# A change to a kernel

A Trainium2 kernel in raw Bass. Each change is traced through the code before it is run; then its result is given, and at the end why.

## The inputs

The reference program's inputs, by name, type and shape:

~~~text
L0_attn_hidden_states: float32 [4, 256, 512]
L0_attn_w_q: float32 [512, 4096]
L0_attn_w_k: float32 [512, 1024]
L0_attn_w_v: float32 [512, 1024]
L0_attn_w_o: float32 [4096, 512]
L0_attn_w_lq: float32 [512, 128]
L0_attn_w_lk: float32 [128, 4096]
L0_attn_w_lv: float32 [512, 4096]
L0_attn_w_lo: float32 [4096, 512]
L0_ffn_w12: float32 [1024, 512]
L0_ffn_b12: float32 [1024]
L0_ffn_w3: float32 [512, 512]
L0_ffn_b3: float32 [512]
L1_attn_qkv_w: float32 [512, 1536]
L1_attn_qkv_b: float32 [1536]
L1_attn_out_w: float32 [512, 512]
L1_attn_out_b: float32 [512]
L1_ffn_U1: float32 [512, 128]
L1_ffn_V1: float32 [128, 2752]
L1_ffn_U2: float32 [1376, 128]
L1_ffn_V2: float32 [128, 512]
L1_ffn_b1: float32 [2752]
L1_ffn_b2: float32 [512]
~~~

## The kernel

This version passes the check below. Parts that the changes do not touch are left out, as marked.

~~~python
from contextlib import ExitStack
import numpy as np
import concourse.bass as bass
from concourse import mybir
F32 = mybir.dt.float32
F32R = mybir.dt.float32r
ALU = mybir.AluOpType
ACT = mybir.ActivationFunctionType
P = 128
BATCH, SEQ, DIM = 4, 256, 512
TOKENS = BATCH * SEQ
TILES = TOKENS // P
KC = DIM // P
CH = 512
HI, LO = 0, 1
# ... lines 16 to 18 left out
GH = HEADS0 // KVH
G_CHUNKS = 19
# ... lines 21 to 35 left out
F0_CHUNKS = (KC * 2 * M0 * P + M0 * DIM) // CH
F1_COLS = KC * P + 2 * M1 * P + M1 * P + DIM
# ... lines 38 to 42 left out
GR1, HG1 = 4, 8
A1_CHUNKS = (KC * 3 * DIM + KC * DIM) // CH
LAST = [0, 3, 6, 9, 1, 4, 7, 10, 2, 5, 8]
# ... lines 46 to 53 left out
T_ID = 0
T_MH = T_ID + P
T_HEAD = T_MH + 2
T_FIRST = T_HEAD + 2
# ... lines 58 to 60 left out
T_SIN = T_COS + 2 * SEQ
T_R1 = T_SIN + 2 * SEQ
T_ALL = T_R1 + 4 * 2 * D1
# ... lines 64 to 66 left out
RAW = 4
def constants():
# ... lines 69 to 71 left out
    for at, value in ((T_M0, 1e30), (T_M1, 66504.0)):
# ... lines 73 to 75 left out
    ang = np.outer(np.arange(SEQ, dtype=np.float32), inv).astype(np.float32)
    cos = np.concatenate([np.cos(ang), np.cos(ang)], 1).T
    sin = np.concatenate([-np.sin(ang), np.sin(ang)], 1).T
    scale = np.float32(-1.0 / np.sqrt(HD))
    t[:, T_COS:T_COS + SEQ] = cos * scale
    t[:, T_COS + SEQ:T_COS + 2 * SEQ] = cos
    t[:, T_SIN:T_SIN + SEQ] = sin * scale
    t[:, T_SIN + SEQ:T_SIN + 2 * SEQ] = sin
    half = D1 // 2
    inv = (1.0 / np.float32(10000.0) ** (np.arange(0, half, dtype=np.float32) / np.float32(half))).astype(np.float32)
    ang = (np.arange(SEQ, dtype=np.float32)[:, None] * inv[None, :]).astype(np.float32)
# ... lines 87 to 89 left out
    t[:, T_HEAD:T_HEAD + 2] = np.arange(P)[:, None] // D1 % 2 == np.arange(2)[None, :]
    t[:, T_MH:T_MH + 2] = -0.5
    return t
def program(nc, x_in, w_in, table_in, bias_in, rows_in, out):
    ctx = ExitStack()
    with ctx:
        def sem(name):
            return ctx.enter_context(nc.semaphore(name))
        def sb(scope, name, shape, dt=F32):
            return scope.enter_context(nc.sbuf_tensor(name, shape, dt))
        x = sb(ctx, "x", [P, TILES, DIM])
        table = sb(ctx, "table", [P, T_ALL])
        biases = sb(ctx, "biases", [P, B_ALL])
        row = sb(ctx, "row", [P, DIM])
# ... lines 104 to 113 left out
        W = [sb(ctx, f"W{i}", [P, G_CHUNKS * CH], F32R) for i in (HI, LO)]
        xnA = [sb(ctx, f"xnA{i}", [P, KC, CH], F32R) for i in (HI, LO)]
        pz = [W[i][:, A1_CHUNKS * CH:(A1_CHUNKS + 2) * CH].rearrange("p (s n) -> p s n", s=2)
              for i in (HI, LO)]
        with ExitStack() as a:
# ... lines 119 to 122 left out
            with ExitStack() as s:
                qk = [sb(s, f"qk{i}", [P, 6, SEQ], F32R) for i in (HI, LO)]
                lvv = sb(s, "lvv", [P, 2, LVW])
                pt0 = sb(s, "pt0", [P, 2, 3 * P])
                oT0 = [sb(s, f"oT0_{i}", [P, 4, SEQ], F32R) for i in (HI, LO)]
                lqT = [sb(s, f"lqT{i}", [P, TOKENS], F32R) for i in (HI, LO)]
                s0 = sb(s, "s0", [P, 4, 3 * P])
                normed = sb(s, "normed", [P, 4, DIM])
            with ExitStack() as s:
                WF1 = [sb(s, f"WF1_{i}", [P, F1_CHUNKS * CH], F32R) for i in (HI, LO)]
                h1 = [sb(s, f"h1_{i}", [P, 2, CH], F32R) for i in (HI, LO)]
                b_qk = sb(s, "b_qk", [P, 2 * DIM])
        with ExitStack() as a:
            kT = sb(a, "kT", [P, 2, SEQ])
            qz = sb(a, "qz", [P, 2, 2, SEQ])
            vz = sb(a, "vz", [P, 2, 2, 2, P])
            pt1 = sb(a, "pt1", [P, 4, 3 * P])
            oT1 = [sb(a, f"oT1_{i}", [P, 6, SEQ], F32R) for i in (HI, LO)]
            qk1 = sb(a, "qkB", [P, 2, 2, 2 * DIM])
            v1 = sb(a, "v1", [P, 2, DIM])
# ... lines 143 to 146 left out
            b_val = sb(a, "b_val", [P, DIM])
        bank = [ctx.enter_context(nc.psum_tensor(f"bank{i}", [P, CH], F32)) for i in range(8)]
        ident = table[:, T_ID:T_ID + P]
# ... lines 150 to 162 left out
        class Stream:
# ... lines 164 to 166 left out
            def __init__(self, n, turns=1):
                self.n, self.turns, self.base, self.at = n, turns, Stream.done, []
                per = [len(range(s, n, RAW)) for s in range(RAW)]
                for j in range(n):
                    s = j % RAW
                    before = Stream.used[s] + j // RAW
                    if j >= RAW:
                        prev = Stream.done + j - RAW
                    elif turns > 1:
                        prev = Stream.done - n + max(range(s, n, RAW))
                        assert Stream.last[s] is not None and Stream.last[s] <= Stream.done
# ... lines 178 to 180 left out
                    self.at.append((s, before, per[s], prev))
# ... lines 182 to 186 left out
            def load(self, sp, j, source, g=None):
                s, before, per, prev = self.at[j]
                turn = 0 if g is None else g
                if prev is not None:
                    sp.wait_ge(w_split, prev + 1 + turn * self.n)
                sp.dma_start(raw[:, s, :], source).then_inc(raw_loaded[s], 16)
            def split_hi(self, act, j, dst, g=None):
                s, before, per, _ = self.at[j]
                turn = 0 if g is None else g
                act.wait_ge(raw_loaded[s], 16 * (before + 1) + turn * (16 * per))
                nc.scalar.copy(dst[HI], raw[:, s, :]).then_inc(w_hi, 1)
            def split_lo(self, dve, j, dst, g=None):
                s = self.at[j][0]
                turn = 0 if g is None else g
# ... lines 201 to 208 left out
            def ready(self, eng, j, g=None):
                turn = 0 if g is None else g
                eng.wait_ge(w_split, self.base + j + 1 + turn * self.n)
        def chunk(w, c):
            return [w[i][:, c * CH:(c + 1) * CH] for i in (HI, LO)]
# ... lines 214 to 220 left out
        st_f1b = Stream(F1_CHUNKS)
# ... lines 222 to 228 left out
        def at_least(eng, s, value):
            if not isinstance(value, int) or value > 0:
                eng.wait_ge(s, value)
# ... lines 232 to 241 left out
        def ln_apply(dve, n, slot, xt, to=None):
            dve.wait_ge(ln_rstd, n + 1)
            if to is None:
                at_least(dve, ln_turned, n - 1)
            nc.vector.tensor_scalar(work[:, slot, :] if to is None else to, xt, mean_var[:, slot, 0:1],
                                    rstd[:, slot:slot + 1], ALU.subtract, ALU.mult).then_inc(ln_xn, 1)
        def ln_power(pool, n, slot):
            pool.wait_ge(ln_var, n + 1)
            nc.gpsimd.tensor_tensor(rstd[:, slot:slot + 1], var_eps[:, slot:slot + 1],
                                    table[:, T_MH:T_MH + 1], ALU.pow).then_inc(ln_rstd, 1)
        def ln_turn(pe, n, slot, b, buffer=work, banks=1):
            pe.wait_ge(ln_xn, n + 1)
            at_least(pe, ln_done, n + 1 - banks)
            for c in range(KC):
                last = nc.tensor.transpose(bank[b][:, c * P:(c + 1) * P],
                                           buffer[:, slot, c * P:(c + 1) * P], ident)
# ... lines 258 to 289 left out
        class FFN:
# ... lines 291 to 317 left out
            def down(self, m):
                if self.layer == 0:
                    at = KC * 2 * M0 * P + m * DIM
                    return lambda i: self.w[i][:, at:at + DIM]
# ... lines 322 to 347 left out
            def ln_tiles(self, k, m):
                t, odd = (m - 4 * k) // 2, m % 2
                if t < 0 or odd or t >= (self.next_tiles if k else 4):
# ... lines 351 to 384 left out
            def tensor(self, pe):
# ... lines 386 to 393 left out
                for i in range(2 * M + self.lag):
# ... lines 395 to 406 left out
                    if i >= self.lag:
                        self.tensor_down(pe, *divmod(i - self.lag, M))
# ... lines 409 to 433 left out
            def tensor_out(self, pe, k, t):
# ... lines 435 to 439 left out
                at = F1_COLS - DIM
                product(bank[self.bank_of(self.o0 + o)][:, :],
                        lambda i: pz[i][:, k, t * P:(t + 1) * P],
                        lambda i: self.w[i][:, at:at + DIM]).then_inc(f_out, 1)
            def tensor_gate_up(self, pe, k, m):
                q = self.m0 + k * self.M + m
                for up in (0, 1):
# ... lines 447 to 455 left out
                    if self.first and q == self.m0 and up == 0:
                        for part in range(2):
                            pe.wait_ge(ln_done, self.ln0 + 2 * part + 2)
                            cols = slice(part * SEQ, (part + 1) * SEQ)
# ... lines 460 to 473 left out
            def tensor_down(self, pe, k, m):
# ... lines 475 to 477 left out
                if self.layer == 0:
                    if self.own and k == 0:
                        st_f0a.ready(pe, FIRST.index(2 * M0 + m))
                    if first and k == 0:
                        at_least(pe, x_written, self.x_before)
# ... lines 483 to 499 left out
            def scalar(self, act):
                M = self.M
                if self.first:
                    for t in range(4):
                        ln_hi_part(act, self.ln0 + t, LNB + t, xn_tile(t))
                        for st, j, dst in self.own[t:t + 1]:
                            st.split_hi(act, j, dst)
                    for st, j, dst in self.own[4:OWN_AHEAD]:
                        st.split_hi(act, j, dst)
                for i in range(2 * M + 1):
# ... lines 510 to 518 left out
                    for st, j, dst in self.splits(i, 0):
                        st.split_hi(act, j, dst)
                    if i < 2 * M:
                        act.wait_ge(f_ready, 2 * q + 1)
                        at_least(act, f_lo, q - 1)
# ... lines 524 to 529 left out
                    for st, j, dst in self.splits(i, 1):
                        st.split_hi(act, j, dst)
# ... lines 532 to 644 left out
        def lot(stream, w, columns):
            return [(stream, j, chunk(w, c)) for j, c in enumerate(columns)]
# ... lines 647 to 653 left out
        ffn0a = FFN(0, WF0, h0, 0, 4, 0, 0, True, lot(st_f0a, WF0, FIRST),
                    lot(st_lq, W, [C_WO + 3]) + lot(st_a0, W, BEFORE), None, lambda pe: a0_latent(pe, 0))
        ffn0b = FFN(0, W, h0, 16, 4, X2, 1, False, (), lot(st_f1a, WF1, range(F1_CHUNKS)),
                    (st_tail, len(TAIL) - 1), first_low_rank, lambda dve: ffn1a.vector_first(dve))
        ffn1a = FFN(1, WF1, h1, 24, 2, X3, 2, False, (), lot(st_a1, W, range(A1_CHUNKS)),
                    (st_f1a, F1_CHUNKS - 1))
        ffn1b = FFN(1, W, h1, 40, 0, X5, 4, False, (), (), (st_f1b, F1_CHUNKS - 1))
# ... lines 661 to 684 left out
        STEPS0 = BATCH * GH
        FILLS, ROPES = 9, 5
        AHEAD = 3
        class Step:
            def __init__(self, g, s):
                self.g, self.s = g, s
                self.batch, self.h = divmod(s, GH)
# ... lines 692 to 694 left out
                self.heads = not (self.last_group and s >= STEPS0)
                self.queries = not (self.last_group and s >= STEPS0 - 2)
                self.key = self.queries and self.h == GH - 2
                self.tokens = slice(self.batch % BATCH * SEQ, (self.batch % BATCH + 1) * SEQ)
                self.added = 1 + 2 * self.batch + g * (2 * BATCH)
# ... lines 700 to 705 left out
            def fill(self, what):
                i = 6 if what == "k" else (0, 5, 7, 8)[self.h] if what == "q" else 1 + what
                n = FILLS * self.batch + i + AHEAD
                return self.g * (BATCH * FILLS) + n, n % 2
            def rope(self, what):
                i = 2 if what == "k" else (0, 1, 3, 4)[self.h]
                n = ROPES * self.batch + i + AHEAD
                return self.g * (BATCH * ROPES) + n, n % 2
            def columns(self, what):
                return slice(SEQ, 2 * SEQ) if what == "k" else slice(0, 2 * SEQ)
# ... lines 716 to 731 left out
        def step_splits(st, late):
# ... lines 733 to 737 left out
            return [(stream, turn.index(c), chunk(W, c)) for c in chunks if c in turn]
# ... lines 739 to 745 left out
        def a0_latent(pe, i):
# ... lines 747 to 750 left out
            for c in range(KC):
                at = (C_WO + 3) * CH + c * P
                last = product(bank[LQB[i]][:, :], lambda p: W[p][:, at:at + P],
# ... lines 754 to 776 left out
        def a0_keys(pe, st):
            dst, to = a0_claim(pe, st, "k"), st.near(2)
            for c in range(KC):
                w = C_K * CH + c * P
                last = product(dst[:, SEQ:2 * SEQ], lambda p: W[p][:, w:w + P],
                               lambda p: xn(p, c, to.tokens), c == 0, c == KC - 1)
            last.then_inc(a_proj, 1)
        def a0_queries(pe, st):
            dst, to = a0_claim(pe, st, "q"), st.near(2)
            for c in range(KC):
                w = (C_Q + to.h) * CH + c * P
                product(dst[:, 0:SEQ], lambda p: W[p][:, w:w + P],
# ... lines 789 to 792 left out
            product(dst[:, SEQ:2 * SEQ], lambda p: W[p][:, w:w + P],
                    lambda p: lqT[p][:, to.tokens]).then_inc(a_proj, 1)
        def a0_values(pe, st, between):
            for i in range(4):
                if st.first and i == 2:
                    between()
                tt, half = divmod(i, 2)
                dst = a0_claim(pe, st, i)
                t = st.tokens.start + tt * P
                for c in range(KC):
                    w = C_LVV * CH + c * LVW + half * HALF
                    last = product(dst[:, 0:HALF], lambda p: xn(p, c, slice(t, t + P)),
                                   lambda p: W[p][:, w:w + HALF], c == 0, c == KC - 1)
# ... lines 806 to 809 left out
        def a0_tensor_step(pe, st, between):
# ... lines 811 to 821 left out
            def turn(k):
# ... lines 823 to 825 left out
                for blk in range(3):
                    last = nc.tensor.transpose(bank[PT][:, blk * P:(blk + 1) * P],
                                               s0[:, s, blk * P:(blk + 1) * P], ident)
                last.then_inc(a_turned, 1)
            def weigh(k):
                before = st.near(-1)
                n, _ = before.inst(k)
                col = before.h * P if k else GH * P
                if before.h == 0 and k == 0:
                    pe.wait_ge(a_proj_free, before.fill(3)[0] + 3)
                pe.wait_ge(a_pt, n + 2)
                pe.wait_ge(a_o_lo, n + 1)
                nc.tensor.matmul(bank[OB][:, 0:SEQ], lvv[:, 0, col:col + P], pt0[:, k, 0:2 * P],
                                 start=True, stop=False)
                nc.tensor.matmul(bank[OB][:, P:SEQ], lvv[:, 1, col:col + P], pt0[:, k, 2 * P:3 * P],
                                 start=False, stop=True).then_inc(a_pv, 1)
            def output(k):
# ... lines 843 to 849 left out
                for tt in range(2):
                    last = product(bank[OUTB[tt]][:, :], lambda p: oT0[p][:, s, tt * P:(tt + 1) * P],
                                   lambda p: W[p][:, w:w + CH], first, end)
# ... lines 853 to 857 left out
            if st.heads:
# ... lines 859 to 878 left out
            if st.h == 0 and st.heads:
# ... lines 880 to 927 left out
        def a0_scalar_step(act, st):
            before = st.near(-1)
            def exponentials(k):
                n, s = st.inst(k)
                act.wait_ge(a_min, n + 3)
                for qt, cols in ((0, slice(0, P)), (1, slice(P, 3 * P))):
                    last = nc.scalar.activation(s0[:, s, cols], s0[:, s, cols], ACT.Exp,
                                                bias=neg_max[:, s, qt:qt + 1], scale=-1.0,
                                                accum_out=row_sum[:, s, qt:qt + 1])
                last.then_inc(a_exp, 1)
            def turned_out(k):
                act.wait_ge(a_turned, before.inst(k)[0] + 1)
                nc.scalar.copy(pt0[:, k, :], bank[PT][:, 0:3 * P]).then_inc(a_pt, 1)
            def result_hi(k):
                n, s = before.inst(k)
                act.wait_ge(a_pv, n + 1)
                nc.scalar.copy(oT0[HI][:, s, :], bank[OB][:, 0:SEQ]).then_inc(a_o_hi, 1)
# ... lines 945 to 947 left out
            if before.queries:
                a0_rope_hi(act, before, "q")
            if st.heads:
# ... lines 951 to 953 left out
            if st.heads:
# ... lines 955 to 960 left out
            for stream, j, dst in step_splits(st, False):
                stream.split_hi(act, j, dst, turn_of)
# ... lines 963 to 968 left out
            for stream, j, dst in step_splits(st, True):
                stream.split_hi(act, j, dst, turn_of)
# ... lines 971 to 1010 left out
        def a0_cosine(dve, st, what):
# ... lines 1012 to 1016 left out
            nc.vector.tensor_tensor(work[:, 2 + s, cols], bank[fs][:, cols],
                                    table[:, T_COS + cols.start:T_COS + cols.stop],
# ... lines 1019 to 1026 left out
        def a0_vector_step(dve, st, between):
            before = st.near(-1)
            def minima(k):
# ... lines 1030 to 1033 left out
                nc.vector.tensor_tensor_reduce(s0[:, s, 0:P], score_columns(k, 0), table[:, T_M0:T_M0 + P],
                                               1.0, 3e38, ALU.add, ALU.min, neg_max[:, s, 0:1])
                nc.vector.tensor_tensor_reduce(s0[:, s, P:3 * P], score_columns(k, 1),
                                               table[:, T_M0 + P:T_M0 + 3 * P],
# ... lines 1038 to 1043 left out
            def result_lo(k):
                n, s = before.inst(k)
                dve.wait_ge(a_o_hi, n + 1)
                nc.vector.tensor_tensor(oT0[LO][:, s, :], bank[OB][:, 0:SEQ], oT0[HI][:, s, :].bitcast(F32),
                                        ALU.subtract).then_inc(a_o_lo, 1)
            def values(i):
                tt, half = divmod(i, 2)
# ... lines 1051 to 1055 left out
            if before.queries:
                a0_rotate(dve, before, "q")
            if st.heads:
# ... lines 1059 to 1066 left out
            if st.heads:
# ... lines 1068 to 1081 left out
            if st.h == 1 and not st.second:
                done = st.near(-2)
                for tt in range(2):
                    xt = x[:, 2 * (done.batch % BATCH) + tt, :]
                    dve.wait_ge(a_out, done.added + tt)
                    nc.vector.tensor_tensor(xt, xt, bank[OUTB[tt]][:, :], ALU.add).then_inc(a_added, 1)
            if st.h == 0 and st.heads:
# ... lines 1089 to 1109 left out
        def a0_sine(pool, st, what):
            n, s = st.rope(what)
            cols = st.columns(what)
            pool.wait_ge(a_swapped, n + 1)
            nc.gpsimd.tensor_tensor(work[:, s, cols], work[:, s, cols],
                                    table[:, T_SIN + cols.start:T_SIN + cols.stop],
                                    ALU.mult).then_inc(a_sin, 1)
        def a0_rope_lo(pool, st, what):
            n, s = st.rope(what)
            pool.wait_ge(a_rope_hi, n + 1)
            hi, lo = st.target(what)
            nc.gpsimd.tensor_tensor(lo, work[:, 2 + s, st.columns(what)], hi.bitcast(F32),
                                    ALU.subtract).then_inc(a_rope_lo, 1)
        def a0_gpsimd_step(pool, st):
            if st.near(-1).queries:
                a0_rope_lo(pool, st.near(-1), "q")
            if st.key:
                a0_sine(pool, st, "k")
            for k in range(2 if st.heads else 0):
                n, s = st.inst(k)
                pool.wait_ge(a_inv, n + 1)
                nc.gpsimd.tensor_tensor(s0[:, s, 0:P], s0[:, s, 0:P],
                                        inv_sum[:, s, 0:1].to_broadcast([P, P]), ALU.mult)
                nc.gpsimd.tensor_tensor(s0[:, s, P:3 * P], s0[:, s, P:3 * P],
                                        inv_sum[:, s, 1:2].to_broadcast([P, 2 * P]),
                                        ALU.mult).then_inc(a_norm, 1)
            if st.key:
                a0_rope_lo(pool, st, "k")
            if st.queries:
                a0_sine(pool, st, "q")
            for t in next_moments(st):
                ln_power(pool, 16 + t, t % 2)
        b_proj = sem("b_proj")
        b_biased = sem("b_biased")
        b_sin = sem("b_sin")
        b_cos = sem("b_cos")
        b_rope = sem("b_rope")
        b_prep = sem("b_prep")
        b_k = sem("b_k")
        b_q = sem("b_q")
        b_zero = sem("b_zero")
        b_v = sem("b_v")
        b_scores = sem("b_scores")
        b_min = sem("b_min")
        b_exp = sem("b_exp")
        b_inv = sem("b_inv")
        b_norm = sem("b_norm")
        b_turned = sem("b_turned")
        b_pt = [sem("b_pt_even"), sem("b_pt_odd")]
        b_pv = sem("b_pv")
        b_o_hi = sem("b_o_hi")
        b_o_lo = sem("b_o_lo")
        b_out = sem("b_out")
        b_row = sem("b_row")
        b_added = sem("b_added")
        LN1 = 32
        LAST_AT = [20, 20, 21, 22, 23, 24, 25, 26, 27, 28, 29]
        SCORE, PTB, OUT1, FILL = (0, 1, 2, 3), (4, 5), 6, 7
        PER_BATCH = 2 * GR1
        QUADS = BATCH * PER_BATCH
        STEPS1 = QUADS + 1
        SLOTS = 8
        ORING = 6
        PROJ = [(0, 0), (1, 0), (0, 1), (1, 1), (2, 0), (2, 1)]
        PROJ_STEP = {1: 0, 2: 1, 3: 2, 4: 3, 7: 4}
        def fill_of(n):
            b, s = divmod(n, PER_BATCH)
            if n >= QUADS:
                return None
            if s == 0:
                return ("proj", b, 5)
            if s in PROJ_STEP and b + 1 < BATCH:
                return ("proj", b + 1, PROJ_STEP[s])
            if s in (5, 6) and b > 0:
                return ("out", b - 1, s - 5)
            return None
        def norm_of(n):
            b, s = divmod(n, PER_BATCH)
            if n >= QUADS:
                return None
            if b + 1 == BATCH:
                return (b, s) if s < 4 else None
            if s == PER_BATCH - 1 and b + 2 < BATCH:
# ... lines 1193 to 1200 stand in the diff
            FILL_USES += [("norm", *norm_of(n))] if norm_of(n) else []
        FILL_USES += [("out", BATCH - 1, 0)]
        def norm_no(b, tt):
            return LN1 + 2 + 2 * b + tt
        def rope_no(b, i):
            return 4 * b + i
        def fill_released(eng, use):
            at = FILL_USES.index(use)
            if at == 0:
                eng.wait_ge(x_written, X4)
                return
            kind, b, i = FILL_USES[at - 1]
            if kind == "proj":
                eng.wait_ge(b_biased, 6 * b + i + 1)
            elif kind == "norm":
                eng.wait_ge(ln_done, norm_no(b, i) + 1)
            else:
                eng.wait_ge(b_added, 2 * b + i + 1)
        def proj_bank(b, i):
            return bank[i] if b == 0 and i < 5 else bank[FILL]
        def b_tensor(pe):
            pe.wait_ge(f_mul, ffn1b.m0)
            st_a1.ready(pe, A1_CHUNKS - 1)
            for i in range(5):
                if i == 4:
                    pe.wait_ge(x_written, X4)
                b_tensor_project(pe, 0, i)
            b_tensor_prepare(pe, 0, 0)
            b_tensor_norm(pe, 0, 0)
            b_tensor_scores(pe, 0)
            for n in range(STEPS1):
                b_tensor_step(pe, n)
            pe.wait_ge(b_min, 4 * QUADS)
            ffn1b.tensor_first(pe)
            fill_released(pe, ("out", BATCH - 1, 0))
            b_tensor_out(pe, BATCH - 1, 0, bank[FILL])
            b_tensor_out(pe, BATCH - 1, 1, bank[SCORE[3]])
        def b_tensor_project(pe, b, i):
            j, tt = PROJ[i]
            pe.wait_ge(ln_done, LN1 + 2 * b + tt + 1)
            dst = proj_bank(b, i)
            for c in range(KC):
                w = c * 3 * DIM + j * DIM
# ... lines 1244 to 1258 stand in the diff
            ln_turn(pe, norm_no(b, i), i % 2, FILL)
        def b_tensor_out(pe, b, tt, dst):
            pe.wait_ge(b_o_lo, GR1 * (b + 1))
            for g in range(GR1):
                w = (KC * 3 + g) * CH
                last = product(dst[:, :], lambda p: oT1[p][:, (GR1 * b + g) % ORING, tt * P:(tt + 1) * P],
                               lambda p: W[p][:, w:w + CH], g == 0, g == GR1 - 1)
            last.then_inc(b_out, 1)
        def rows(j):
            return slice(32 * j, 32 * (j + 1))
        def b_tensor_scores(pe, n):
            group, odd = divmod(n, 2)
            if n == 0:
                pe.wait_ge(b_biased, 4)
            if not odd:
                pe.wait_ge(b_q, group + 1)
            at_least(pe, b_min, 4 * n)
            for qt in range(2):
                cols = slice(qt * P, qt * P + (qt + 1) * P)
                for j in range(4):
                    last = nc.tensor.matmul(bank[SCORE[j]][:, cols],
                                            qz[rows(j), group % 2, odd, qt * P:(qt + 1) * P],
                                            kT[rows(j), group % 2, 0:(qt + 1) * P], start=True, stop=True)
            last.then_inc(b_scores, 1)
        def b_tensor_step(pe, n):
            def weigh(m):
                group, odd = divmod(m, 2)
# ... lines 1286 to 1292 stand in the diff
                    for j in range(4):
                        last = nc.tensor.matmul(bank[OUT1][rows(j), tt * P:SEQ],
                                                vz[:, group % 2, odd, tt, 32 * j:32 * (j + 1)],
                                                pt1[:, j, tt * 2 * P:(tt + 2) * P],
                                                start=odd == 0 and tt == 0, stop=odd == 1 and tt == 1)
                if odd:
                    last.then_inc(b_pv, 1)
            def turn(m, j):
                if m == 0 and j == 0:
                    pe.wait_ge(b_biased, 5)
                pe.wait_ge(b_norm, 4 * m + j + 1)
                at_least(pe, b_pt[j % 2], 2 * m + j // 2)
                for blk in range(3):
                    last = nc.tensor.transpose(bank[PTB[j % 2]][:, blk * P:(blk + 1) * P],
                                               s1[:, (4 * m + j) % SLOTS, blk * P:(blk + 1) * P], ident)
                last.then_inc(b_turned, 1)
            if n >= 1:
                turn(n - 1, 2)
                turn(n - 1, 3)
            if fill_of(n):
                kind, b, i = fill_of(n)
                fill_released(pe, (kind, b, i))
                if kind == "proj":
                    b_tensor_project(pe, b, i)
                else:
                    b_tensor_out(pe, b, i, bank[FILL])
            if n >= 1:
                weigh(n - 1)
            if n + 1 < QUADS:
                b_tensor_scores(pe, n + 1)
            if n < QUADS:
                turn(n, 0)
                turn(n, 1)
            if prep_of(n):
                b_tensor_prepare(pe, *prep_of(n))
            if norm_of(n):
                b_tensor_norm(pe, *norm_of(n))
        def b_scalar(act):
            act.wait_ge(x_written, X4)
            first_use(ACT.Exp)
            b_scalar_masks(act, 0, 0)
            b_scalar_norm(act, 0, 0)
            for n in range(STEPS1):
                b_scalar_step(act, n)
# ... lines 1337 to 1345 stand in the diff
        def b_pt_copy(eng, m, j):
            eng.wait_ge(b_turned, 4 * m + j + 1)
            copy = nc.vector.tensor_copy if j == 3 else nc.scalar.copy
            copy(pt1[:, j, :], bank[PTB[j % 2]][:, 0:3 * P]).then_inc(b_pt[j % 2], 1)
        def b_scalar_step(act, n):
            def exponentials(j):
                s = (4 * n + j) % SLOTS
                act.wait_ge(b_min, 4 * n + j + 1)
                for qt, cols in ((0, slice(0, P)), (1, slice(P, 3 * P))):
                    last = nc.scalar.activation(s1[:, s, cols], s1[:, s, cols], ACT.Exp,
                                                bias=b_neg_max[:, s, qt:qt + 1], scale=-1.0,
                                                accum_out=b_row_sum[:, s, qt:qt + 1])
                last.then_inc(b_exp, 1)
            here, before = n < QUADS, n >= 1
            if before and norm_of(n - 1):
                b_scalar_norm(act, *norm_of(n - 1))
            if here:
                exponentials(0)
# ... lines 1364 to 1374 stand in the diff
                nc.scalar.copy(oT1[HI][:, group % ORING, :], bank[OUT1][:, 0:SEQ]).then_inc(b_o_hi, 1)
            if here:
                b_pt_copy(act, n, 0)
                b_pt_copy(act, n, 1)
            if n == QUADS:
                first_use(ACT.Silu)
            for i in last_splits(n):
                st_f1b.split_hi(act, i, chunk(W, LAST[i]))
        def last_splits(n):
            return [i for i in range(F1_CHUNKS) if LAST_AT[i] == n]
        def tile_of(b, tt):
            return x[:, 2 * b + tt, :]
        def b_vector(dve):
            dve.wait_ge(x_written, X4)
            dve.wait_ge(b_qk_loaded, 16)
            b_vector_biased(dve, 0, 0)
            b_vector_biased(dve, 0, 1)
            b_vector_rotate(dve, 0, 0)
            b_vector_biased(dve, 0, 2)
            b_vector_rotate(dve, 0, 1)
            b_vector_biased(dve, 0, 3)
            b_vector_rotate(dve, 0, 2)
            b_vector_moments(dve, 0, (0, 1))
            b_vector_rotate(dve, 0, 3)
            dve.wait_ge(b_val_loaded, 16)
            b_vector_biased(dve, 0, 4)
            b_vector_keys(dve, 0, 0)
            b_vector_apply(dve, 0, (0, 1))
            b_vector_norm(dve, 0, 0)
            for n in range(STEPS1):
                b_vector_step(dve, n)
            ffn1b.vector_first(dve)
            b_vector_added(dve, BATCH - 1, 0, bank[FILL])
            b_vector_added(dve, BATCH - 1, 1, bank[SCORE[3]])
            dve.wait_ge(b_added, TILES)
            dve.sem_inc(x_written, 1)
        def per_head(ap):
            return ap.rearrange("p (h d) -> p h d", d=D1)
        def angles(kind, tt):
            c = T_R1 + (kind * 2 + tt) * D1
            return table[:, c:c + D1].unsqueeze(1).to_broadcast([P, HEADS1, D1])
        def projected(b, i):
            j, tt = PROJ[i]
            return qk1[:, b % 2, tt, j * DIM:(j + 1) * DIM] if j < 2 else v1[:, tt, :]
        def b_vector_biased(dve, b, i):
            j, _ = PROJ[i]
            dve.wait_ge(b_proj, 6 * b + i + 1)
            if j == 2:
                at_least(dve, b_v, GR1 * b)
            nc.vector.tensor_tensor(projected(b, i), proj_bank(b, i)[:, :], b_qk[:, j * DIM:(j + 1) * DIM] if j < 2 else b_val[:, :],
                                    ALU.add).then_inc(b_biased, 1)
        def b_vector_cosine(dve, b, i):
            (j, tt), r = PROJ[i], rope_no(b, i)
            to = projected(b, i)
            dve.wait_ge(b_sin, r + 1)
            nc.vector.tensor_tensor(per_head(to), per_head(to), angles(2 * j, tt), ALU.mult).then_inc(b_cos, 1)
        def b_vector_turned(dve, b, i):
            r, to = rope_no(b, i), projected(b, i)
            dve.wait_ge(b_cos, r + 1)
            nc.vector.tensor_tensor(to, to, work[:, 2 + r % 2, :], ALU.add).then_inc(b_rope, 1)
        def b_vector_rotate(dve, b, i):
            b_vector_cosine(dve, b, i)
            b_vector_turned(dve, b, i)
        def b_vector_keys(dve, b, g):
            group = GR1 * b + g
            dve.wait_ge(b_prep, group + 1)
            nc.vector.tensor_copy(kT[:, group % 2, :], bank[OUT1][:, SEQ:2 * SEQ]).then_inc(b_k, 1)
        def norm_source(b, i):
            return x[:, i, :] if b + 1 == BATCH else tile_of(b + 1, i)
        def b_vector_moments(dve, b, tiles):
            for i in tiles:
                ln_moments(dve, norm_no(b, i), i % 2, norm_source(b, i))
        def b_vector_apply(dve, b, tiles):
            for i in tiles:
                ln_apply(dve, norm_no(b, i), i % 2, norm_source(b, i))
        def b_vector_norm(dve, b, i):
            ln_lo_part(dve, norm_no(b, i), FILL, xn_tile(i))
        def norms_after(n):
            b, s = divmod(n, PER_BATCH)
            if s == PER_BATCH - 2 and b + 1 < BATCH:
                return b + 1, (0, 1)
            if s == 1 and b + 1 == BATCH:
                return b, (2, 3)
            return None
        def b_vector_added(dve, b, tt, src):
            dve.wait_ge(b_out, 2 * b + tt + 1)
            dve.wait_ge(b_row, 2 * b + tt + 1)
            nc.vector.tensor_tensor(tile_of(b, tt), tile_of(b, tt), src[:, :], ALU.add).then_inc(b_added, 1)
        def b_vector_step(dve, n):
            def minima(j):
                s = (4 * n + j) % SLOTS
                if j == 0:
                    dve.wait_ge(b_scores, n + 1)
                    if n >= 2:
                        dve.wait_ge(b_turned, 4 * (n - 1))
                    dve.sem_inc(passed, 1)
                nc.vector.tensor_tensor_reduce(s1[:, s, 0:P], bank[SCORE[j]][:, 0:P],
                                               table[:, T_M1:T_M1 + P],
                                               1.0, 3e38, ALU.add, ALU.min, b_neg_max[:, s, 0:1])
                nc.vector.tensor_tensor_reduce(s1[:, s, P:3 * P], bank[SCORE[j]][:, P:3 * P],
                                               table[:, T_M1 + P:T_M1 + 3 * P],
                                               1.0, 3e38, ALU.add, ALU.min,
                                               b_neg_max[:, s, 1:2]).then_inc(b_min, 1)
            def inverses(pair):
                s = (4 * n + 2 * pair) % SLOTS
                dve.wait_ge(b_exp, 4 * n + 2 * pair + 2)
                nc.vector.reciprocal(b_inv_sum[:, s:s + 2, :].rearrange("p s (q c) -> p s q c", c=2),
                                     b_row_sum[:, s:s + 2, :].unsqueeze(3).to_broadcast([P, 2, 2, 2])
                                     ).then_inc(b_inv, 1)
            fill = fill_of(n)
            roped = fill_of(n - 1) if n else None
            roped = roped[1:] if roped and roped[0] == "proj" and roped[2] < 4 else None
            here, before = n < QUADS, n >= 1
            if here:
                minima(0)
                minima(1)
            if before and norm_of(n - 1):
                b_vector_norm(dve, *norm_of(n - 1))
            if here:
                minima(2)
                minima(3)
            if before and prep_of(n - 1):
                b_vector_keys(dve, *prep_of(n - 1))
            if before:
                b_pt_copy(dve, n - 1, 3)
            if here:
                inverses(0)
            if roped:
# ... lines 1503 to 1508 stand in the diff
                inverses(1)
            if before and n % 2 == 0:
                group = n // 2 - 1
                dve.wait_ge(b_o_hi, group + 1)
                nc.vector.tensor_tensor(oT1[LO][:, group % ORING, :], bank[OUT1][:, 0:SEQ],
                                        oT1[HI][:, group % ORING, :].bitcast(F32),
                                        ALU.subtract).then_inc(b_o_lo, 1)
            if roped:
# ... lines 1517 to 1524 stand in the diff
            nc.gpsimd.memset(vz[:, 1, :, :, :], 0.0).then_inc(b_zero, 1)
            for i in range(4):
                b_sine(pool, 0, i)
            for i in range(2):
                ln_power(pool, norm_no(0, i), i)
            pool.wait_ge(row_loaded, 16 * 4)
            pool.wait_ge(b_zero, 2)
            for n in range(STEPS1):
                b_gpsimd_step(pool, n)
        def b_sine(pool, b, i):
            (j, tt), r = PROJ[i], rope_no(b, i)
            pool.wait_ge(b_biased, 6 * b + i + 1)
            at_least(pool, b_rope, r - 1)
            halves = lambda ap: ap.rearrange("p (h a d) -> p h a d", a=2, d=D1 // 2)
            t = T_R1 + ((2 * j + 1) * 2 + tt) * D1
            src, dst = halves(projected(b, i)), halves(work[:, 2 + r % 2, :])
            for a in range(2):
                sin = table[:, t + a * (D1 // 2):t + (a + 1) * (D1 // 2)]
                last = nc.gpsimd.tensor_tensor(dst[:, :, a, :], src[:, :, 1 - a, :],
                                               sin.unsqueeze(1).to_broadcast([P, HEADS1, D1 // 2]),
                                               ALU.mult)
            last.then_inc(b_sin, 1)
        VALUES_AT = {1: 0, 2: 1, 4: 2, 6: 3}
        def b_gpsimd_step(pool, n):
            b, s = divmod(n, PER_BATCH)
            def normalise(j):
                at = (4 * n + j) % SLOTS
                if j % 2 == 0:
                    pool.wait_ge(b_inv, 2 * n + j // 2 + 1)
                blocks = s1[:, at, :].rearrange("p (c k) -> p c k", c=3)
                nc.gpsimd.tensor_tensor(blocks, blocks,
                                        b_inv_sum[:, at, 1:4].unsqueeze(2).to_broadcast([P, 3, P]),
                                        ALU.mult).then_inc(b_norm, 1)
            def values(g):
                group = GR1 * b + g
                pool.wait_ge(b_biased, 6 * (b + 1))
                if group >= 2:
                    pool.wait_ge(b_pv, group - 1)
                heads = lambda ap: ap.rearrange("p t (h a d) -> p t h a d", a=2, d=D1)
                for odd in range(2):
                    last = nc.gpsimd.tensor_copy(heads(vz[:, group % 2, odd, :, :])[:, :, :, odd, :],
                                                 heads(v1[:, :, g * P:(g + 1) * P])[:, :, :, odd, :])
                last.then_inc(b_v, 1)
            roped = fill_of(n - 1) if n else None
            if roped and roped[0] == "proj" and roped[2] < 4:
                b_sine(pool, *roped[1:])
            if n < QUADS and s in VALUES_AT:
                values(VALUES_AT[s])
            if n < QUADS:
                normalise(0)
                normalise(1)
            if n < QUADS and s in (2, 4):
                tt = s // 2 - 1
                nc.gpsimd.tensor_tensor(tile_of(b, tt), tile_of(b, tt), row[:, :], ALU.add).then_inc(b_row, 1)
            if n < QUADS:
                normalise(2)
                normalise(3)
            for i in norms_after(n)[1] if norms_after(n) else ():
                ln_power(pool, norm_no(norms_after(n)[0], i), i % 2)
            for i in last_splits(n):
                st_f1b.split_lo_pool(pool, i, chunk(W, LAST[i]))
        block = ctx.enter_context(nc.Block())
        @block.sync
        def _(sp):
            def flat(n):
                return w_in[n, :, :]
            xr = x_in.rearrange("(t p) d -> t p d", p=P)
            sp.dma_start(x[:, 0, :], xr[0]).then_inc(x_loaded[0], 16)
            sp.dma_start(table[:, 0:T_FIRST], table_in[:, 0:T_FIRST]).then_inc(table_loaded, 16)
            sp.dma_start(biases[:, :], bias_in).then_inc(table_loaded, 16)
            for t in range(1, 4):
                sp.dma_start(x[:, t, :], xr[t]).then_inc(x_loaded[t], 16)
            for j in range(F0_CHUNKS):
                st_f0a.load(sp, j, flat(W_F0A + FIRST[j]))
                if j == 3:
                    for t in range(4, TILES):
                        sp.dma_start(x[:, t, :], xr[t]).then_inc(x_loaded[t], 16)
                    sp.dma_start(row[:, :], rows_in[0]).then_inc(row_loaded, 16)
            st_lq.load(sp, 0, flat(W_LQ))
            rest = range(T_FIRST, T_ALL + 1, (T_ALL - T_FIRST) // 4)
            for j in range(len(BEFORE)):
                st_a0.load(sp, j, flat(W_A0 + j))
                if j in (2, 5, 8, 11):
                    at = slice(rest[j // 3], rest[j // 3 + 1])
                    sp.dma_start(table[:, at], table_in[:, at]).then_inc(table_rest, 16)
# ... lines 1610 to 1626 left out
            for j in range(F1_CHUNKS):
                st_f1b.load(sp, j, flat(W_F1 + LAST[j]))
# ... lines 1629 to 1681 left out
def lay_out_weights(a):
# ... lines 1683 to 1687 left out
    for g in range(KVH):
        kv = slice(g * HD, (g + 1) * HD)
        hs = slice(g * GH * HD, (g + 1) * GH * HD)
        heads = [slice((g * GH + h) * HD, (g * GH + h + 1) * HD) for h in range(GH)]
        groups.append(chunks_of(np.concatenate(
            [by_rows(wk[:, kv])] + [by_rows(wq[:, h]) for h in heads] + [wlk[:, hs]]
# ... lines 1694 to 1711 left out
def lay_out_biases(a):
# ... lines 1713 to 1719 left out
    rows = np.broadcast_to(rows.reshape(6, 1, DIM), (6, P, DIM))
    return b, np.ascontiguousarray(rows)
def kernel(**inputs):
# ... lines 1723 to 1727 left out
    arrays = {"x": a["L0_attn_hidden_states"].reshape(TOKENS, DIM), "weights": weights,
# ... lines 1729 to 1731 left out
    args.append(nc.dram_tensor("out", (TOKENS, DIM), F32, kind="ExternalOutput").ap())
    program(nc, *args)
    r = run_bass_kernel_spmd(nc, [{f"in_{n}": v for n, v in arrays.items()}], core_ids=[0])
    return r.results[0]["out"].reshape(BATCH, SEQ, DIM)
~~~

## The check

Each version is built for the chip and then run in the instruction-level simulator with its race detector on. The run must end, and the outputs must be finite and agree with the reference within bounds. A version can fail by a data race, a semaphore race, a deadlock, NaN or inf, wrong values, a read of memory that it has not written, or a refusal by the build. The simulator fills memory that was never written with NaN and refuses most reads of bytes that still belong to an earlier tile. The race detector takes semaphore waits and drains, with what follows from them, as order. Queue order serves between TensorE's matmuls and transposes, except in the row-tile case below; on another engine it does not order a compute instruction's write after an earlier compute instruction's read, whatever the distance. It also counts as data races, when nothing orders them, two engines on one PSUM bank and 32-partition quadrant, reads included; two matmuls from different row tiles of one tiling mode into one bank and quadrant; and two Pool instructions in which different Q7 cores both read or both write the same 16 partitions, the cores being counted from each operand's start partition. A wait on an engine's compute instruction covers its earlier compute instructions. Most reads of SBUF or PSUM bytes last written under another tensor's name are refused, padding included.

## Change 1, to the kernel above

~~~diff
--- before.py
+++ after.py
@@ -1193,8 +1193,9 @@
                 return b + 1, 0
             return (b, 1) if s == 0 else None
         def prep_of(n):
-            group = n // 2 + 1
-            return divmod(group, GR1) if n % 2 == 0 and n + 2 < QUADS else None
+            if n == 0:
+                return 0, 1
+            return divmod((n + 3) // 2, GR1) if n % 2 and n + 3 < QUADS else None
         FILL_USES = [("norm", 0, 0)]
         for n in range(QUADS):
             FILL_USES += [fill_of(n)] if fill_of(n) else []
@@ -1244,15 +1245,18 @@
                 last = product(dst[:, :], lambda p: xn(p, c, slice(tt * P, (tt + 1) * P)),
                                lambda p: W[p][:, w:w + DIM], c == 0, c == KC - 1)
             last.then_inc(b_proj, 1)
+        def queries_turned(tt):
+            return bank[PTB[tt]][:, 3 * P:4 * P]
         def b_tensor_prepare(pe, b, g):
             group = GR1 * b + g
             pe.wait_ge(b_rope, rope_no(b, 3) + 1)
-            at_least(pe, b_o_lo, group - 1)
-            for j in range(2):
-                for tt in range(2):
-                    c = j * DIM + g * P
-                    last = nc.tensor.transpose(bank[OUT1][:, j * SEQ + tt * P:j * SEQ + (tt + 1) * P],
-                                               qk1[:, b % 2, tt, c:c + P], ident)
+            at_least(pe, b_q, group)
+            for tt in range(2):
+                nc.tensor.transpose(queries_turned(tt), qk1[:, b % 2, tt, g * P:(g + 1) * P], ident)
+            for tt in range(2):
+                c = DIM + g * P
+                last = nc.tensor.transpose(bank[OUT1][:, SEQ + tt * P:SEQ + (tt + 1) * P],
+                                           qk1[:, b % 2, tt, c:c + P], ident)
             last.then_inc(b_prep, 1)
         def b_tensor_norm(pe, b, i):
             fill_released(pe, ("norm", b, i))
@@ -1286,7 +1290,6 @@
                 if not odd:
                     pe.wait_ge(b_v, group + 1)
                     at_least(pe, b_o_lo, group)
-                    pe.wait_ge(b_q, min(group + 2, QUADS // 2))
                 for s in b_pt:
                     pe.wait_ge(s, 2 * (m + 1))
                 for tt in range(2):
@@ -1337,9 +1340,11 @@
         def b_scalar_masks(act, b, g):
             group = GR1 * b + g
             act.wait_ge(b_k, group + 1)
-            for odd in range(2):
-                last = nc.scalar.activation(qz[:, group % 2, odd, :], bank[OUT1][:, 0:SEQ], ACT.Copy,
-                                            scale=table[:, T_HEAD + odd:T_HEAD + odd + 1])
+            for tt in range(2):
+                for odd in range(2):
+                    last = nc.scalar.activation(qz[:, group % 2, odd, tt * P:(tt + 1) * P],
+                                                queries_turned(tt), ACT.Copy,
+                                                scale=table[:, T_HEAD + odd:T_HEAD + odd + 1])
             last.then_inc(b_q, 1)
         def b_scalar_norm(act, b, i):
             ln_hi_part(act, norm_no(b, i), FILL, xn_tile(i))
@@ -1364,11 +1369,11 @@
                 exponentials(1)
             if before:
                 b_pt_copy(act, n - 1, 2)
-            if before and prep_of(n - 1):
-                b_scalar_masks(act, *prep_of(n - 1))
             if here:
                 exponentials(2)
                 exponentials(3)
+            if before and prep_of(n - 1):
+                b_scalar_masks(act, *prep_of(n - 1))
             if before and n % 2 == 0:
                 group = n // 2 - 1
                 act.wait_ge(b_pv, group + 1)
@@ -1503,6 +1508,8 @@
                 b_vector_cosine(dve, *roped)
             if norms_after(n - 1):
                 b_vector_apply(dve, *norms_after(n - 1))
+            if norms_after(n):
+                b_vector_moments(dve, *norms_after(n))
             if fill and fill[0] == "proj":
                 b_vector_biased(dve, *fill[1:])
             if here:
@@ -1517,8 +1524,6 @@
                 b_vector_turned(dve, *roped)
             if fill and fill[0] == "out":
                 b_vector_added(dve, *fill[1:], bank[FILL])
-            if norms_after(n):
-                b_vector_moments(dve, *norms_after(n))
         def b_gpsimd(pool):
             pool.wait_ge(x_written, X4)
             nc.gpsimd.memset(vz[:, 0, :, :, :], 0.0).then_inc(b_zero, 1)
~~~

### Trace

1. Hunks in diff order.
 - `prep_of`: schedule moves from even steps to step 0 and odd steps.
 - `queries_turned` and `b_tensor_prepare`: query transposes move from `bank[OUT1][:, 0:SEQ]` (bank 6) to columns 384:512 of banks 4 and 5. The `b_o_lo` wait becomes `at_least(pe, b_q, group)`. Key transposes stay in bank 6, columns 256:512.
 - `weigh`: loses `pe.wait_ge(b_q, min(group + 2, QUADS // 2))`.
 - `b_scalar_masks`: four ScalarE reads of banks 4 and 5, writing 128-column halves of `qz`.
 - `b_scalar_step`: masks move after `exponentials(3)`.
 - `b_vector_step`: `b_vector_moments` moves before `b_vector_biased`.

2. Schedule count. QUADS = 4 × 8 = 32. New `prep_of`: n=0 gives (0,1); n=1 gives group 2, n=3 group 3, n=5 group 4 = (1,0), n=27 group 15 = (3,3); n=29 fails `n + 3 < QUADS`. Group 0 is in the prologue. All 16 groups are prepared exactly once.

3. Operands. 3P:4P is columns 384 to 511 of a 512-column fp32 bank: in range, and unused by `turn`, which writes 0:384. The transpose writes PSUM and ScalarE reads it, both legal. `qz` halves cover 0:128 and 128:256 for both `odd` values, so every byte that `b_tensor_scores` reads has a writer.

4. Who else uses banks 4 and 5 before the first prepare? `proj_bank` returns `bank[i] if b == 0 and i < 5`, so projection (0,4), the value projection of tile 0, lands in all 512 columns of bank 4. Its reader is DVE `b_vector_biased(dve, 0, 4)`, which increments `b_biased` to 5. The old first writer of bank 4 after that was `turn(0, 0)`, guarded by `if m == 0 and j == 0: pe.wait_ge(b_biased, 5)`.

5. Does the prologue's prepare have that guard? `b_tensor` runs projections 0 to 4, then `b_tensor_prepare(pe, 0, 0)`. Its waits are `pe.wait_ge(b_rope, rope_no(b, 3) + 1)`, that is b_rope >= 4, and `at_least(pe, b_q, 0)`, which emits nothing. DVE order in `b_vector`: `b_vector_rotate(dve, 0, 3)` (b_rope reaches 4), then `dve.wait_ge(b_val_loaded, 16)`, then `b_vector_biased(dve, 0, 4)`. The increment to 4 comes before the read of bank 4, so it cannot cover that read. After it, TensorE writes `queries_turned(0)`, bank 4 columns 384:512, while VectorE reads bank 4 columns 0:512. No wait orders the two.

6. Could another wait order them indirectly? TensorE's earlier waits are on `ln_done`, `x_written` and `f_mul`, plus the `st_a1` weights; none stands after `b_vector_biased(0, 4)`, since DVE issues that only after the rotation whose b_rope the prepare waits on. The old prepare wrote only bank 6 here, so it needed no such wait. The same bytes are involved as well as the same bank and quadrants. If the transpose wins, columns 384:512 of the value projection are replaced by turned queries. This is a race on every schedule.

7. Is step 0 guarded? TensorE does `turn(0, 0)` into bank 4, `turn(0, 1)` into bank 5, then `b_tensor_prepare(pe, 0, 1)`: b_rope >= 4 is met, and b_q >= 1 comes from masks run before ScalarE's step 0. ScalarE then reads bank 4 in `b_pt_copy(act, 0, 0)` after `b_turned >= 1`. The prepare has no `b_pt` wait, so its write of bank 4 is unordered with that read: the columns differ (384:512 against 0:384), but it is one bank and the same quadrants. The Trainium skill's PSUM page says any two engines on one bank and quadrant collide, whether bytes overlap or not. A second race.

8. Mask reads, middle trip n=1. Group 2 is turned at the end of TensorE step 1; ScalarE masks run in step 2 after `exponentials(3)`. TensorE step 2 reaches `turn(2, 0)` into bank 4 with b_norm >= 9 and b_pt[0] >= 4. The first depends on exponentials 0 and 1 only; the second on `b_pt_copy(act, 1, 2)`, issued before the masks. `b_tensor_scores(pe, 3)` is odd and does not wait on b_q. So `turn(2, 0)` may write bank 4 while the masks read it. A third race. For n=0 the group-1 masks are ordered: `b_tensor_scores(pe, 2)` waits b_q >= 2 before `turn(1, 0)`.

9. Removed `weigh` wait: may bank 6 now be written while DVE copies keys? `weigh(m)` waits `b_pt[1]` for 2(m+1), which includes `b_pt_copy(dve, m, 3)`. In DVE step m+1 that copy is issued after `b_vector_keys`. A wait on an engine's compute instruction covers its earlier compute instructions, so the key copy precedes the matmuls. This access is ordered.

10. Accumulation in bank 6. A prepare at odd n stands between `weigh(n - 1)`, the even half that opens the group with `start=odd == 0 and tt == 0`, and `weigh(n)`, which adds with start false. The PSUM page says a `first_mm` write clears the bits of the whole bank on its quadrants; if the fp32 key transposes carry that flag, the even half's sum is overwritten. The flag is set in the builder's `transpose`, which is not visible, so wrong values stay a possible further fault. At the old even steps the group was already closed.

11. Deadlock? `prep_of(5)` waits b_rope >= 8. Projection (1,3) is filled at step 4, biased on DVE in step 4, and its sine, cosine and final addition are DVE and Pool work of step 5. DVE step 5 needs b_scores >= 6 and `b_turned` from `turn(4, 3)`, both issued by TensorE before the end of step 5. No cycle shows.

12. Moved moments: `b_vector_apply(norms_after(n - 1))` still stands in front, and `ln_power` waits `ln_var`. The body of `ln_moments` is left out, so nothing more is claimed there.

13. Weighing. The earliest fault is step 5: TensorE's query transpose into bank 4 against DVE's read of projection (0,4), on overlapping bytes with no order between them. Steps 7 and 8 add further bank conflicts. Possible wrong values from step 10 would be met later. The forecast is a data race on PSUM bank 4.

Verdict before the run: it fails with a data race (chance of passing: 2 in 100).

### Result

The version failed with a data race.

~~~text
PsumBankConflict: PSUM bank conflict (core 0): PE WRITE(bank4) and the earlier DVE READ(bank4) both use PSUM bank 4, partitions 0-31, and nothing orders them: the earlier instruction is DVE instruction #2507 and engine PE is only synchronized with DVE instructions through #2506.
Prior Instruction I-21963 : DVE TensorTensor wait:S[b_proj]>=5 out=[dt.float32@v1_set:[[1024, 128], [1, 512]]] in=[dt.float32@bank4_set:[[512, 128], [1, 512]], dt.float32@b_val_set:[[512, 128], [1, 512]]] op=AluOpType.add  update:S[b_biased]++1
Current Instruction I-11200 :  PE Matmult wait:S[b_rope]>=4 out=[dt.float32@bank4_set+384:[[512, 128], [1, 128]]] in=[dt.float32@table_set:[[2052, 128], [1, 128]], dt.float32@qkB_set:[[4096, 128], [1, 128]]] start_tensor_calc=True stop_tensor_calc=True is_transpose=True tile_size=(128, 128) tile_position=(0, 0) 
~~~

## Trying a fix

Step 5 found it: DVE #2507, the `b_proj` >= 5 addition, reads bank 4; PE's `b_rope` >= 4 wait reaches only #2506 before the write at +384. A `b_biased` wait supplies the order. Steps 7, 8 and 10, and bank 5's mask reads, are mended too.

~~~diff
--- before.py
+++ after.py
@@ -1194,7 +1194,6 @@
             return (b, 1) if s == 0 else None
         def prep_of(n):
-            if n == 0:
-                return 0, 1
-            return divmod((n + 3) // 2, GR1) if n % 2 and n + 3 < QUADS else None
+            group = n // 2 + 1
+            return divmod(group, GR1) if n % 2 == 0 and n + 2 < QUADS else None
         FILL_USES = [("norm", 0, 0)]
         for n in range(QUADS):
@@ -1251,6 +1250,9 @@
             group = GR1 * b + g
             pe.wait_ge(b_rope, rope_no(b, 3) + 1)
+            pe.wait_ge(b_biased, 5)
             at_least(pe, b_q, group)
+            at_least(pe, b_o_lo, group - 1)
             for tt in range(2):
+                at_least(pe, b_pt[tt], 4 * group - 3)
                 nc.tensor.transpose(queries_turned(tt), qk1[:, b % 2, tt, g * P:(g + 1) * P], ident)
             for tt in range(2):
@@ -1341,4 +1343,5 @@
             group = GR1 * b + g
             act.wait_ge(b_k, group + 1)
+            at_least(act, b_pt[1], 4 * group - 2)
             for tt in range(2):
                 for odd in range(2):
~~~

`b_biased` >= 5 includes DVE #2507. Even steps keep key transposes outside open sums, after `b_o_lo`, and let `b_tensor_scores(pe, n + 2)` hold the next turns behind the masks. With n = 2 * (group - 1), the `b_pt` counts 2n + 1 and 2n + 2 order both banks' copies. Every awaited increment appears reachable without a later PE instruction. The left-out `ln_moments` under the moved moments is the main remaining risk. Chance of passing: 86 in 100.

The patched version passed the check.

The pass bears out the missing order; the patched version was not run on a chip. The patch cures the fault, but gives up the odd-step schedule and restores the `b_o_lo` wait. After the prologue, `b_biased` >= 5 is redundant; `b_tensor` could hold it once. No hunk was run alone. "without a later PE instruction" fails for the masks' `b_pt[1]` wait: it needs `turn(n, 3)`, issued after the prepare. The risk named from the left-out `ln_moments` was a guess.

## Why change 1 failed

The deciding rule is in the check: two engines on one PSUM bank and quadrant need an order, even on other columns. Before the change the prepare stayed in bank 6, so the guard in `turn(0, 0)` was enough. The Trainium skill's PSUM page says the hardware does not arbitrate. A chip run could be harmed by an error and wrong reads if the accesses meet, or by 128 lost value columns if the write lands first (not run).

The trace in hindsight. The forecast was right. Steps 4 to 6 decided it.

Step 8 is false in "For n=0 the group-1 masks are ordered". Those masks also read bank 5, and `turn(0, 3)` writes it before TensorE reaches the `b_q` >= 2 wait. ScalarE has waited only `b_turned` >= 3, and `turn(0, 3)` makes it 4, so that pair is unordered too (not run).

Step 10 left the flag open. The message prints `start_tensor_calc=True` for the query transpose, and the key transposes use the same call, so by the PSUM page's `first_mm` rule the lost even half is likely real (not run). The patched version prepares at even steps, after the odd `weigh` closes the group. Queries stay in banks 4 and 5. The `b_pt` wait in the prepare orders step 7's pair; the masks' `b_pt[1]` wait orders bank 5's reads. Step 8's pair is ordered because `b_tensor_scores(pe, n + 2)` now waits for the masks before the next turns.

To carry over. When an access is moved into spare columns of a PSUM bank, list every earlier and later access to that bank in the same 32-partition quadrants, prologue included. Check that waits or drains, directly or through what follows from them, order each access of another engine against the moved write, and against each read of the moved data likewise.
